# A change to a kernel

A Trainium2 kernel in raw Bass. Each change is traced through the code before it is run; then its result is given, and at the end why.

## The inputs

The reference program's inputs, by name, type and shape:

~~~text
L0_attn_x: float32 [8, 512, 256]
L0_attn_qkv_w: float32 [768, 256]
L0_attn_qkv_b: float32 [768]
L0_attn_w1w: float32 [64, 256]
L0_attn_w2w: float32 [64, 256]
L0_attn_r1w: float32 [64, 256]
L0_attn_r2w: float32 [64, 256]
L0_attn_memv_w: float32 [256, 256]
L0_attn_memv_b: float32 [256]
L0_attn_memg_w: float32 [16, 256]
L0_attn_memg_b: float32 [16]
L0_attn_mem_scale: float32 [16]
L0_attn_iter_mix: float32 []
L0_attn_out_w: float32 [256, 256]
L0_attn_out_b: float32 [256]
L0_attn_decay_logits: float32 [16]
L0_ffn_w1: float32 [4, 256, 1024]
L0_ffn_b1: float32 [4, 1024]
L0_ffn_w2: float32 [4, 1024, 256]
L0_ffn_b2: float32 [4, 256]
L0_ffn_wr: float32 [256, 4]
L0_ffn_br: float32 [4]
~~~

## The kernel

This version passes the check below. Parts that the changes do not touch are left out, as marked.

~~~python
from contextlib import ExitStack
import numpy as np
import concourse.bass as bass
from concourse import mybir
F32, F16, BF16, I32 = mybir.dt.float32, mybir.dt.float16, mybir.dt.bfloat16, mybir.dt.int32
ACT = mybir.ActivationFunctionType
ALU = mybir.AluOpType
AX = mybir.AxisListType
P = 128
B, T, D, H = 8, 512, 256, 16
DH = D // H
KC = D // P
C = T // P
NP2 = H // 2
# ... lines 15 to 24 left out
N = B * T
# ... lines 26 to 36 left out
def stages_of_a_step():
    shorter = {
        0: [("o_tokens", 0), ("o_tokens", 1), ("o_tokens", 2), ("memory_scores", 0), ("o_tokens", 3), ("values_in", 0)],
        1: [("memory_gates", 0), ("values_in", 1), ("lines_in", 0), ("values_in", 2), ("lines_in", 1), ("values_in", 3), ("z", 0), ("z", 1), ("lines_in", 2)],
        2: [("z", 2), ("lines_in", 3), ("z", 3), ("weights", 6), ("weights", 7), ("split", 0), ("z_rows", 0), ("z_rows", 1), ("z_rows", 2)],
        3: [("z_rows", 3), ("weights", 8), ("projection", 0), ("projection", 1), ("weights", 9), ("projection", 2), ("projection", 3), ("nothing", 0), ("layernorm", 0), ("weights", 10)],
        4: [("queries", 0), ("layernorm", 1), ("queries", 1), ("layernorm", 2), ("norms", 0), ("queries", 2), ("layernorm", 3)],
        5: [("layernorm", 4), ("queries", 3), ("layernorm", 5), ("layernorm", 6), ("layernorm", 7), ("weights", 11), ("weights", 12), ("nothing", 1)],
        6: [("first_weights", 0), ("normalise", 0), ("normalise", 1), ("normalise", 2), ("x1_rows", 0), ("x1_rows", 1), ("first_weights", 1), ("normalise", 3)],
        7: [("x1_rows", 2), ("x1_rows", 3), ("first_weights", 2), ("weights", 13)],
        8: [("logits", 0), ("memory", 0), ("memory", 1), ("first_weights", 3)],
        9: [("gates", 0), ("rank", 0), ("weights", 14), ("weights", 15), ("nothing", 2), ("nothing", 3), ("memory", 2), ("memory", 3)],
        10: [("first_weights", 4), ("memory", 4), ("first_weights", 5), ("maxima_rows", 0)],
# ... lines 50 to 53 left out
    maxima = {1: 3, 2: 5, 3: 6, 4: 2, 5: 3, 6: 6, 7: 5, 8: 5, 9: 3, 10: 2}
    order, piece, top = [], 0, 0
    for n in range(14):
        scores = [("scores", piece + q) for q in range((4, 4, 2)[n % 3] if n < 12 else 0)]
        piece += len(scores)
        tops = [("maxima", top + q) for q in range(maxima.get(n, 0))]
# ... lines 60 to 69 left out
    for h in range(H):
        order.insert(order.index(("maxima", h + 22)) + 1, ("flip", h))
    return order
class Count:
# ... lines 74 to 82 left out
    def value(self):
        return self.k * self.a + self.b
def value(i):
    return i.value() if isinstance(i, Count) else i
class Counter:
    def __init__(self, eng, apart=False):
        self.eng, self.apart, self.k, self.product, self.sums, self.turn = eng, apart, None, {}, [], 0
    def __call__(self, count):
        if isinstance(count, int):
            return count
        eng = self.eng
        assert count.a >= 0 and count.b >= 1
        if self.apart:
            eng.nop(nofuse=True)
# ... lines 97 to 99 left out
        if not self.sums:
            self.sums = [eng.alloc_register(f"{eng.engine.name}_sum{n}") for n in range(4)]
        if count.a not in self.product:
            self.product[count.a] = eng.alloc_register(f"{eng.engine.name}_times{count.a}")
        if count.a not in self.ready:
            self.ready.add(count.a)
            eng.reg_mul(self.product[count.a], eng.to_reg(count.k), count.a)
        self.turn += 1
        out = self.sums[self.turn % 4]
        eng.reg_add(out, self.product[count.a], count.b)
        return out
    def stand(self, i):
        if isinstance(i, Count):
            self.eng.nop(nofuse=True)
def attention_and_ffn(nc, x_tok, x_tr, w_proj, qk_bias, v_bias, mem_bias, gate_bias, mem_scale, iter_mix, decay_logits, w_out,
                      out_bias, w_route, b_route, w_1, b_1, w_2, b_2, out):
    ctx = ExitStack()
    with ctx:
        sb = lambda name, shape, dt: ctx.enter_context(nc.sbuf_tensor(name, shape, dt))
        ps = lambda name: ctx.enter_context(nc.psum_tensor(name, [P, 512], F32))
        sem = lambda name: ctx.enter_context(nc.semaphore(name))
        dram = lambda name, shape, dt: nc.dram_tensor(name, shape, dt, kind="Internal").ap()
        q_rows = dram("q_rows", (2, 33, NP2, T), F16)
        k_rows = dram("k_rows", (2, 33, NP2, T), F16)
# ... lines 124 to 136 left out
        arena_a = sb("arena_a", [P, 73728 // 4], F32)
        arena_b = sb("arena_b", [P, 59552 // 4], F32)
        q_st, k_st = [None, None], [None, None]
        q_st[0], at = carve(arena_a, 0, (NP2, T), F16)
        k_st[0], at = carve(arena_a, at, (2, NP2, T), F16)
        q_st[1], at = carve(arena_a, at, (NP2, T), F16)
        k_st[1], at = carve(arena_a, at, (2, NP2, T), F16)
        decay_t, at = carve(arena_a, at, (H, 2 * P), F32)
        mv_even, at = carve(arena_a, at, (C, D), F32)
        probs, after_probs = carve(arena_b, 0, (10, T), F32)
        w_stage, _ = carve(arena_b, 0, (KC, COL_END), F32)
        w_hi, at = carve(arena_b, after_probs, (KC, COL_END), F16)
        w_lo, at = carve(arena_b, at, (KC, COL_END), F16)
        x_f, at = carve(arena_b, at, (KC, T), F32)
# ... lines 151 to 154 left out
        qk_parts, at = carve(arena_b, at, (4, 2, T), F16)
        v_aug, at = carve(arena_b, at, (C, H, 32), F32)
# ... lines 157 to 163 left out
        at = 0
# ... lines 165 to 171 left out
        g_32, at = carve(arena_b, at, (4, ROWS), F32)
        base, at = carve(arena_b, at, (E, D), F32)
        c_all, at = carve(arena_b, at, (E, D), F32)
        assert at <= after_raw
        b2_all, at = carve(arena_b, after_raw, (E, D), F32)
        tau, at = carve(arena_b, at, (TABLE,), F32)
        over, at = carve(arena_b, at, (TABLE,), F32)
        in_expert, at = carve(arena_b, at, (TABLE,), F32)
        tokens_of, at = carve(arena_b, at, (TABLE,), F32)
        rows_to, at = carve(arena_b, at, (TABLE,), F32)
        past, at = carve(arena_b, at, (E - 1, TABLE,), F32)
        tab_f, at = carve(arena_b, at, (3, TABLE,), F32)
        tab_i, at = carve(arena_b, at, (2, TABLE,), I32)
        b1_now, at = carve(arena_b, at, (2, HC,), F32)
        gate_now, at = carve(arena_b, at, (2, 2,), F32)
        gate_part, at = carve(arena_b, at, (3, 2,), F32)
        token_now, at = carve(arena_b, at, (2, 2,), I32)
        c_sum, at = carve(arena_b, at, (D,), F32)
        bst_f, at = carve(arena_b, at, (BLOCKS, 6), F32)
        mean_var_f, at = carve(arena_b, at, (BLOCKS, 2), F32)
        rs_f, at = carve(arena_b, at, (4, BLOCKS), F32)
        shift_f, at = carve(arena_b, at, (BLOCKS,), F32)
        n_tok, at = carve(arena_b, at, (E,), I32)
        n_int, at = carve(arena_b, at, (E,), I32)
        starts, at = carve(arena_b, at, (E + 1,), F32)
        assert at <= 59552
        fin, at = carve(arena_a, 0, (BLOCKS, D), F32)
# ... lines 199 to 202 left out
        before = sb("before", [P, P], BF16)
# ... lines 204 to 249 left out
        flip = zs[:, 0, 0:P]
# ... lines 251 to 253 left out
        mean_var = sb("mean_var", [P, C, 2], F32)
        rs = sb("rs", [P, 4, C], F32)
        shift = sb("shift", [P, C], F32)
        h_tab = o_t[0:H, 0:2, :].rearrange("p a t -> p (a t)")[:, 0:P + T]
        h_tmp = sb("h_tmp", [H, 3], F32)
        h_rat = o_t[0:H, 2, :]
        lg = sb("lg", [P, C, E], F32)
        beaten = sb("beaten", [P, C, E, E], F32)
        place = sb("place", [P, C, E], F32)
        chosen = sb("chosen", [P, 2, C, E], F32)
        taken = sb("taken", [P, C, E], BF16)
        picked = sb("picked", [P, 2, C, E], F32)
        lk = sb("lk", [P, 2, C], F32)
        gk = sb("gk", [P, 2, C], F32)
        slot_f = sb("slot_f", [P, C, E], F32)
        slot_k = sb("slot_k", [P, 2, C], F32)
        slot_i = sb("slot_i", [P, 2, 2, C], I32)
        first_free = sb("first_free", [P, E], F32)
        token = sb("token", [P, C], F32)
        n_tiles = sb("n_tiles", [P, E], F32)
        count = sb("count", [P, E], F32)
        more = sb("more", [P, E], F32)
        less_tiles = sb("less_tiles", [P, E], F32)
        last_tile = sb("last_tile", [P, 1], F32)
        st_ps = [ps(f"st{n}") for n in range(2)]
        sm_ps = [ps(f"sm{n}") for n in range(3)]
        pv_ps = ps("pv")
        y_ps = [pv_ps, sm_ps[2]]
        ms_ps = [ps(f"ms{n}") for n in range(2)]
        flip_ready, flip_done = map(sem, ("flip_ready", "flip_done"))
        small_in, w_in, w_rest_in, const_in, act_const, w_hi_done, dve_const, decay_set, decay_chain, tab_out, tab_in, rows_init = map(sem, (
            "small_in", "w_in", "w_rest_in", "const_in", "act_const", "w_hi_done", "dve_const", "decay_set", "decay_chain", "tab_out", "tab_in", "rows_init"))
# ... lines 286 to 292 stand in the diff
        vm_ready, v_done, mv_done, ln_ready, ln_done = map(sem, (
            "vm_ready", "v_done", "mv_done", "ln_ready", "ln_done"))
        pool_chain, dve_chain_n, dve_chain_m, dve_chain_t, dve_chain_o, dve_chain_g, dve_chain_s = map(sem, (
            "pool_chain", "dve_chain_n", "dve_chain_m", "dve_chain_t", "dve_chain_o", "dve_chain_g", "dve_chain_s"))
        sq_done, ninv_done, outer_done, cs_ready, cs_read, memarg_done, memexp_done = map(sem, (
            "sq_done", "ninv_done", "outer_done", "cs_ready", "cs_read", "memarg_done", "memexp_done"))
        ot_ready, ot_read, z_done, zt_ready, zt_done, op_ready, y_done = map(sem, (
            "ot_ready", "ot_read", "z_done", "zt_ready", "zt_done", "op_ready", "y_done"))
        res_in = [sem(f"res_in{n}") for n in range(2)]
        bias_ready, bias_done, mvb_done, norm_ready = map(sem, ("bias_ready", "bias_done", "mvb_done", "norm_ready"))
        res_done, x1_done, x1_out_s, x1t_ready, x1t_done, lg_ready, lg_done = map(sem, (
# ... lines 304 to 310 stand in the diff
            "gb_done", "gb_hi_done", "gb_lo_done", "c_ready", "c_read", "base_done"))
        rows_x_in = [sem(f"rows_x_in{n}") for n in range(2)]
        xt_ready, xt_hi_s, xt_lo_s, row_info, u_ready, gelu_done, ghi_done, hid_done = map(sem, (
            "xt_ready", "xt_hi_s", "xt_lo_s", "row_info", "u_ready", "gelu_done", "ghi_done", "hid_done"))
        y_ready, y_read, yg_done, added, b1_set, f_chain = map(sem, ("y_ready", "y_read", "yg_done", "added", "b1_set", "f_chain"))
# ... lines 316 to 321 stand in the diff
        stages = stages_of_a_step()
        def run(mine, i, ab, c, t):
            at = i if isinstance(i, int) else None
            parts = {"maxima": ab, "maxima_rows": ab, "queries": ab, "split": ab, "flip": at == 0, "first_weights": at == B, "weights": at == B + 1, "nothing": at == B + 1}
            for stage in ("o_tokens", "memory_gates", "z", "z_rows", "projection", "layernorm", "normalise", "x1_rows", "logits", "gates", "rank"):
                parts[stage] = t
            parts["memory_scores"], parts["last_memory_scores"] = t and at != B + 1, at == B
            for stage, n in stages:
                if parts.get(stage, c) and stage in mine:
                    mine[stage](n)
        def schedule(eng, step):
            step(0, 0, True, False, False)
            step(1, 1, True, True, False)
            with eng.Fori(0, (B - 2) // 2) as k:
                step(Count(k, 2, 2), 0, True, True, True)
                step(Count(k, 2, 3), 1, True, True, True)
            step(B, 0, False, True, True)
            step(B + 1, 1, False, False, True)
        def ffn_schedule(eng, tile):
            tile(0, 0, True, False)
            tile(1, 1, True, True)
            tile(2, 0, True, True)
            with eng.Fori(0, (TILES - 3) // 2) as k:
                tile(Count(k, 2, 3), 1, True, True)
                tile(Count(k, 2, 4), 0, True, True)
            tile(TILES, TILES % 2, False, True)
        def place_of(n):
            return (n + C - 1) % C
        def of_pool(blocks):
            return [n for n in blocks if n % 4 == 3]
        def of_act(blocks):
            return [n for n in blocks if n % 4 != 3]
        def half(t):
            return t // 2 if isinstance(t, int) else Count(t.k, t.a // 2, t.b // 2)
        def u_bank(hc):
            return (st_ps[0], st_ps[1], sm_ps[0], sm_ps[1])[hc % 4]
        maxima_blocks = (((0, 3, 0),), ((1, 3, 0),), ((0, 2, 0), (0, 0, 3 * P)), ((1, 2, 0), (1, 0, 3 * P)), ((0, 1, 0), (1, 1, 2 * P)))
        def later(i, n):
            return (i if isinstance(i, int) else i.b) >= n
        @block.sync
        def _(sp):
            n_of = Counter(sp, apart=True)
            bc = lambda a, n: bass.AP(tensor=a.tensor, offset=0, ap=[[0, P], [1, n]])
            sp.dma_start(h_tmp[:, 0:1], decay_logits).then_inc(small_in, 16)
            sp.dma_start(alpha[:, 0:1], bc(iter_mix, 1)).then_inc(small_in, 16)
            def load_x(b):
                sp.dma_start(x_f[:, :, :], x_tr[:, bass.ds(value(b), 1), :, :].rearrange("p o k t -> p (o k) t")).then_inc(x_in, 16)
            load_x(0)
            sp.dma_start(w_stage[:, :, 0:COL_VM], w_proj[:, :, 0:COL_VM]).then_inc(w_in, 16)
            sp.dma_start(w_stage[:, :, COL_VM:], w_proj[:, :, COL_VM:]).then_inc(w_rest_in, 16)
            sp.dma_start(qk_b[:, :], qk_bias).then_inc(const_in, 16)
            sp.dma_start(v_b[:, :], v_bias).then_inc(const_in, 16)
            sp.dma_start(mem_b[:, :], bc(mem_bias, D)).then_inc(const_in, 16)
            sp.dma_start(gate_b[:, :], bc(gate_bias, H)).then_inc(const_in, 16)
            sp.dma_start(mem_s[:, :], bc(mem_scale, H)).then_inc(const_in, 16)
            sp.dma_start(out_b[:, :], bc(out_bias, D)).then_inc(const_in, 16)
            sp.dma_start(w_o[:, :, :], w_out).then_inc(const_in, 16)
            sp.dma_start(w_r[:, :, :], w_route).then_inc(const_in, 16)
            sp.dma_start(b_r[:, :], bc(b_route, E)).then_inc(const_in, 16)
            sp.dma_start(b1_all[:, :, :], b_1).then_inc(const_in, 16)
            sp.wait_ge(zeroed, 3)
            for p in range(2):
                sp.dma_start(q_rows[p, 32:33, :, :], q_st[1][0:1, :, :]).then_inc(rows_init, 16)
                sp.dma_start(k_rows[p, 32:33, :, :], q_st[1][32:33, :, :]).then_inc(rows_init, 16)
            def tables():
                sp.wait_ge(decay_chain, N_TABLES)
                sp.dma_start(decay_rows, h_tab).then_inc(tab_out, 16)
                sp.dma_start(ratio_rows, h_rat).then_inc(tab_out, 16)
                sp.wait_ge(tab_out, 32)
                sp.dma_start(decay_t[:, :, :], bass.AP(tensor=decay_rows.tensor, offset=1, ap=[[1, P], [P + T, H], [1, 2 * P]])).then_inc(tab_in, 16)
                sp.dma_start(delta[:, :], bass.AP(tensor=decay_rows.tensor, offset=2 * P, ap=[[0, P], [P + T, H], [1, 1]]),
                             allow_slow_non_contiguous=True).then_inc(tab_in, 16)
                for n in range(C):
                    sp.dma_start(ratio_t[:, :, place_of(n)], bass.AP(tensor=ratio_rows.tensor, offset=n * P, ap=[[1, P], [T, H]]),
                                 allow_slow_non_contiguous=True).then_inc(tab_in, 16)
                sp.wait_ge(fill_set, 2)
                for e in range(E):
                    sp.dma_start(slots[e * REGION:e * REGION + ROWS, :].rearrange("(m p) d -> p m d", p=P), fillers).then_inc(fill_out, 16)
                sp.dma_start(sums[N:N + ROWS, :].rearrange("(m p) d -> p m d", p=P), fillers[:, :, 0:D]).then_inc(fill_out, 16)
            def load_weights(m):
# ... lines 402 to 413 stand in the diff
                    for m in (0, 1):
                        load_weights(m)
                    sp.wait_ge(ln_ready, 4 * B)
                    sp.wait_ge(xlo_done, B + 1)
                    sp.wait_ge(x_in, 16 * (B + 2))
                    for m in range(4):
                        sp.wait_ge(rows_out[m], 32 * (B + 1))
                    sp.wait_ge(z_done, 4 * (B - 1))
                    for m in (2, 3, 4, 2 * E - 1):
# ... lines 423 to 446 stand in the diff
                    n_of.stand(i)
                    load_x(value(i + 2) % B)
                if t:
                    b = i - 2
                    sp.wait_ge(x1_done, n_of(4 * b + 4))
# ... lines 452 to 457 stand in the diff
                        load_weights(m)
                if ab:
# ... lines 460 to 468 stand in the diff
            sp.wait_ge(table_done, 2)
            def load_rows(t, par):
                first = sp.value_load(tab_i[0:1, 1, bass.ds(value(t), 1)], min_val=0, max_val=E * REGION - ROWS)
                sp.dma_start(rows_x[par], slots[bass.ds(first, ROWS), :].rearrange("(r p) d -> p r d", p=P)).then_inc(rows_x_in[par], 16)
            def tile(t, par, up, down):
                if up:
                    sp.wait_ge(xt_ready, n_of(t + 1))
                    sp.wait_ge(row_info, n_of(t + 1))
                    load_rows(t + 2, par)
            load_rows(0, 0)
            load_rows(1, 1)
            ffn_schedule(sp, tile)
            for n in range(2):
                sp.wait_ge(rows_x_in[n], 16 * ((TILES + 3 - n) // 2))
            sums_by_block = sums[0:N, :].rearrange("(c p) d -> p c d", p=P)
            out_by_block = out.rearrange("(c p) d -> p c d", p=P)
            sp.wait_ge(added, 32 * TILES)
            for g, (first, end) in enumerate(GROUPS):
                sp.dma_start(fin[:, first:end, :], sums_by_block[:, first:end, :]).then_inc(fin_in[g], 16)
            for first, end in GROUPS:
                sp.wait_ge(fin_done, len(of_act(range(end))))
                sp.wait_ge(fin_done_pool, len(of_pool(range(end))))
                sp.dma_start(out_by_block[:, first:end, :], fin[:, first:end, :]).then_inc(out_s, 16)
            sp.wait_ge(out_s, 16 * len(GROUPS))
        @block.gpsimd
        def _(pool):
            n_of = Counter(pool)
            pool.memset(ident[:, :], 0.0).then_inc(pool_chain, 1)
            pool.memset(mask_st[:, :], 0.0).then_inc(pool_chain, 1)
            pool.memset(mask_ts[:, :], 0.0).then_inc(pool_chain, 1)
            pool.wait_ge(pool_chain, 3)
            pool.affine_select(out=ident[:, :], in_=ident[:, :], compare_op=ALU.not_equal, fill=1.0, base=0,
                               pattern=[[-1, P]], channel_multiplier=1).then_inc(ident_set, 1)
            def split_x(b, par):
                pool.wait_ge(xhi_done, n_of(b + 1))
                pool.tensor_tensor(x_lo[par][:, :, 2:], x_f[:, :, :], x_hi[par][:, :, 2:], ALU.subtract).then_inc(xlo_done, 1)
            pool.memset(q_st[1][:, :, :].bitcast(F32), 0.0).then_inc(zeroed, 1)
            pool.memset(q_st[0][:, :, :].bitcast(F32), 0.0).then_inc(zeroed, 1)
            pool.wait_ge(zeroed, 2)
            split_x(0, 0)
            pool.wait_ge(xlo_done, 1)
            pool.memset(q_st[1][32:33, :, :], M_SCALE).then_inc(zeroed, 1)
            pool.wait_ge(zeroed, 3)
            pool.memset(k_st[0][:, :, :, :].bitcast(F32), 0.0).then_inc(zeroed, 1)
# ... lines 513 to 516 left out
            pool.memset(k_st[1][:, :, :, :].bitcast(F32), 0.0).then_inc(zeroed, 1)
# ... lines 518 to 528 left out
                    if min(2 * n, T - 1) - n <= 0:
                        break
                assert done == N_TABLES, done
            def later_constants():
                pool.memset(v_aug[:, :, :, :], 0.0).then_inc(route_set, 1)
                pool.memset(fillers, 0.0).then_inc(route_set, 1)
                pool.memset(before[:, :], 1.0).then_inc(route_set, 1)
                pool.memset(ones_b[:, :], 1.0).then_inc(route_set, 1)
                for e in range(E):
                    pool.memset(iota_e[:, e:e + 1], float(e)).then_inc(route_set, 1)
                    pool.memset(first_slot[:, e:e + 1], float(e * REGION + ROWS)).then_inc(route_set, 1)
                pool.iota(tile_no[:, :], [[1, TABLE]], base=0, channel_multiplier=0, allow_small_or_imprecise_dtypes=True).then_inc(route_set, 1)
                pool.iota(lane[:, :], [[P, C]], base=0, channel_multiplier=1, allow_small_or_imprecise_dtypes=True).then_inc(route_set, 1)
                pool.memset(beaten[:, :, :, :], 0.0).then_inc(route_set, 1)
                pool.memset(flip, 0.0).then_inc(route_set, 1)
                pool.wait_ge(route_set, 16)
                pool.affine_select(out=flip, in_=flip, compare_op=ALU.not_equal, fill=1.0, base=1 - P,
                                   pattern=[[1, P]], channel_multiplier=1).then_inc(route_set, 1)
                pool.memset(v_aug[:, :, :, DH:DH + 1], 1.0).then_inc(route_set, 1)
                pool.memset(fillers[:, :, D + 3:D + 4], -1.0).then_inc(fill_set, 1)
                pool.tensor_scalar(fillers[:, :, D:D + 1], lane[:, 0:2].unsqueeze(2), float(N), None, ALU.add).then_inc(fill_set, 1)
                pool.affine_select(out=before[:, :], in_=before[:, :], compare_op=ALU.is_ge, fill=0.0, base=-1,
                                   pattern=[[1, P]], channel_multiplier=-1).then_inc(route_set, 1)
                pool.tensor_copy(first_free[:, :], first_slot[:, :]).then_inc(route_set, 1)
                pool.tensor_copy(token[:, :], lane[:, :]).then_inc(route_set, 1)
            def load_residual(b, par):
                pool.dma_start(res_of[par][:, :, 0:D], x_tok[bass.ds(value(b), 1), :, :, :].rearrange("o p c d -> p (o c) d")).then_inc(res_in[par], 16)
            def step(i, par, ab, c, t):
                if c:
                    b = i - 1
                    N = 16
                    link = [0]
                    def chain(ins):
                        link[0] += 1
                        ins.then_inc(pool_chain, 1)
                        return 3 + N * b + link[0]
                    if ab:
                        split_x(i + 1, 1 - par)
                    pool.wait_ge(ln_done, n_of(4 * b + 4))
                    if later(i, 2):
                        pool.wait_ge(memarg_done, n_of(b))
                    flat = pts[:, :, :, :, :].rearrange("p a h c d -> p (a h c) d")
                    n = 2 * H * C
                    p1, p2 = flat[:, 0:n, :], flat[:, n:2 * n, :]
                    ta, tb, ln = (v[:, :, :, :].rearrange("p a l d -> p (a l) d") for v in (t1, t2, lines))
                    for at, first in ((0, 0), (3, 1), (5, 2)):
                        m = 3 - first
                        for dst, one, two in ((ta, p1, p2), (tb, p2, p1)):
                            seen = chain(pool.tensor_tensor(dst[:, :, at:at + m], two[:, :, first + 1:4],
                                                            one[:, :, first:first + 1].broadcast_to([P, n, m]), ALU.mult))
                    pool.wait_ge(pool_chain, n_of(seen))
                    seen = chain(pool.tensor_tensor(ln, ta, tb, ALU.subtract))
                    pool.wait_ge(pool_chain, n_of(seen))
                    seen = chain(pool.tensor_tensor(lines[:, 1, :, 1:5:3], t2[:, 1, :, 1:5:3], t1[:, 1, :, 1:5:3], ALU.subtract))
                    pool.wait_ge(pool_chain, n_of(seen))
                    pool.tensor_tensor(ta, ln, ln, ALU.mult).then_inc(sq_done, 1)
                    pool.wait_ge(ninv_done, n_of(b + 1))
                    if not later(i, 2):
                        pool.wait_ge(fill_out, 16 * (E + 1))
                    seen = chain(pool.tensor_tensor(t2[:, 0, :, :], lines[:, 0, :, :], ninv[:, 0, :].unsqueeze(2).broadcast_to([P, H * C, NL]), ALU.mult))
                    pool.wait_ge(pool_chain, n_of(seen))
                    if later(i, 2):
                        pool.wait_ge(cs_ready, n_of(6 * b))
                    by_line = lambda v: v[:, 0, :, :].rearrange("p (h c) a -> p h c a", c=C)
                    for c4 in range(C):
                        seen = chain(pool.tensor_tensor(outer[:, :, c4, :].rearrange("p h (a e) -> p h a e", a=NL),
                                                        by_line(lines)[:, :, c4, :].unsqueeze(3).broadcast_to([P, H, NL, NL]),
                                                        by_line(t2)[:, :, c4, :].unsqueeze(2).broadcast_to([P, H, NL, NL]), ALU.mult))
                    for dst, before_it, own in ((C, C - 1, 0), (C + 1, C, 1)):
                        pool.wait_ge(pool_chain, n_of(seen))
                        seen = chain(pool.tensor_tensor(outer[:, :, dst, :], outer[:, :, before_it, :],
                                                        delta[:, :].unsqueeze(2).broadcast_to([P, H, NL * NL]), ALU.mult))
                        pool.wait_ge(pool_chain, n_of(seen))
# ... lines 602 to 609 left out
                if c:
                    if not later(i, 2):
# ... lines 612 to 615 left out
                if t:
                    res = res_of[par]
                    pool.wait_ge(routed, n_of(i - 1))
                    n_of.stand(i)
# ... lines 620 to 623 left out
                    if ab:
# ... lines 625 to 627 left out
                        n_of.stand(i)
# ... lines 629 to 634 left out
            schedule(pool, step)
            def tile(t, par, up, down):
                if down:
                    for m in range(2):
                        pool.wait_ge(yg_done, n_of(2 * (t - 1) + m + 1))
                        if m == 0 and later(t, 2):
                            pool.wait_ge(added, n_of(32 * (t - 1)))
                        n_of.stand(t)
                        pool.indirect_dma_start(sums, bass.IndirectOffsetOnAxis(ap=token_now[:, 1 - par, m:m + 1], axis=0),
                                                y_out[1 - par][:, m, :], None, compute_op=ALU.add).then_inc(added, 16)
            pool.wait_ge(x1_out_s, 16 * B)
# ... lines 646 to 651 left out
        def _(act):
# ... lines 653 to 656 left out
            def split_x(a, par):
                act.wait_ge(x_in, n_of(16 * a + 16))
# ... lines 659 to 662 left out
            def weights(n):
# ... lines 664 to 667 left out
                if n == 6:
                    act.wait_ge(st_ready, 40 * B)
                act.activation(w_ffn[:, 2 * CHUNK * n:2 * CHUNK * n + CHUNK], raw_chunks(n)[:, 0, :], ACT.Copy, scale=W_SCALE).then_inc(whi_done, 1)
            def queries(a, m):
                act.wait_ge(qk_ready, n_of(4 * a + m + 1))
                if later(a, 1):
                    act.wait_ge(rows_out[m], n_of(32 * a))
                act.activation(qk_parts[:, m, 0, :], ms_ps[m % 2][:, :], ACT.Identity, bias=qk_b[:, m:m + 1]).then_inc(qk_hi, 1)
            def step(i, par, ab, c, t):
                def split_next(_):
                    if later(i, 1):
                        act.wait_ge(ln_ready, n_of(4 * i))
                    split_x(i + 1, 1 - par)
                def values_in(n):
                    b = i - 1
                    act.wait_ge(vm_ready, n_of(4 * b + n + 1))
                    if n == 0 and not later(i, 2):
                        act.wait_ge(route_set, 21)
                    if n == 0 and later(i, 2):
# ... lines 687 to 706 left out
                def lines_out(n):
                    b = i - 1
                    if n == 0 and later(i, 2):
# ... lines 710 to 716 left out
                def exps(piece):
                    b, g, q = i - 1, piece // 10, piece % 10
                    cls = min(q // 4, 2)
                    n = 3 * g + cls
                    act.wait_ge(st_ready, n_of(40 * b + piece + 1))
                    if q % 4 == 0 and (n >= 3 or later(i, 2)):
                        act.wait_ge(pv_done, n_of(12 * b + n - 2))
                    act.activation(probs[:, q, :], st_ps[piece % 2][:, :], ACT.Exp, scale=SCORE_SCALE).then_inc(exp_done, 1)
                def o_out(n):
# ... lines 726 to 729 left out
                    if g == 0 and later(i, 2):
# ... lines 731 to 735 left out
                def maxima_rows(_):
                    for p in range(2):
                        act.wait_ge(mt_ready, n_of(2 * i + p + 1))
                        if p == 0 and later(i, 1):
# ... lines 740 to 744 left out
                run({"first_weights": weights, "weights": weights, "split": split_next, "values_in": values_in, "normalise": normalise,
                     "queries": lambda m: queries(i + 1, m), "flip": flip_out, "z_rows": z_rows, "x1_rows": x1_rows, "lines_in": lines_out,
                     "scores": exps, "values": o_out, "gates": gate_exps, "maxima_rows": maxima_rows,
                     "memory_gates": memory_gates}, i, ab, c, t)
# ... lines 749 to 751 left out
            for m in range(4):
                queries(0, m)
# ... lines 754 to 757 left out
            schedule(act, step)
            act.activation(gelu_warm[:, :], gb[:, 0:1], ACT.Gelu)
            def rows_high(t, par):
                act.wait_ge(xt_ready, n_of(t + 1))
                if later(t, 2):
                    act.wait_ge(u_ready, n_of(HC * (t - 1)))
                act.activation(xt_hi[par], ms_ps[0][:, :].rearrange("p (k t) -> p k t", k=KC), ACT.Copy).then_inc(xt_hi_s, 1)
            def tile(t, par, up, down):
                if up:
                    act.wait_ge(b1_set, n_of(t + 1))
                    for hc in range(HC):
                        act.wait_ge(u_ready, n_of(HC * t + hc + 1))
                        if hc >= 4 or later(t, 1):
# ... lines 771 to 782 left out
        def _(pe):
# ... lines 784 to 786 left out
            def queries_and_keys(a, par, m, out):
# ... lines 788 to 791 left out
                last.then_inc(qk_ready, 1)
            def step(i, par, ab, c, t):
                if not later(i, 2):
                    reader = [(qk_lo, 4 * i + 3), (qk_lo, 4 * i + 4)]
# ... lines 796 to 807 left out
                def next_queries(m):
                    if m == 0:
                        pe.wait_ge(xlo_done, n_of(i + 2))
                    queries_and_keys(i + 1, 1 - par, m, bank(m % 2, qk_lo, 4 * (i + 1) + m + 1))
# ... lines 812 to 821 left out
                def scores(piece):
                    b, g, q = i - 1, piece // 10, piece % 10
                    ks, qs = k_st[1 - par], q_st[1 - par]
                    if piece == 0:
                        pe.wait_ge(mrow_in, n_of(32 * b + 32))
                        if not later(i, 2):
                            pe.wait_ge(flip_done, H)
                    if piece >= 2 or later(i, 2):
                        pe.wait_ge(exp_done, n_of(40 * b + piece - 1))
                    out = st_ps[piece % 2]
                    if q < 4:
                        blocks = [(4 * g + q, 0, 0)]
                    elif q < 8:
                        blocks = [(4 * g + q - 4, 1, 0), (4 * g + q - 4, 3, 3 * P)]
                    else:
                        blocks = [(4 * g + 2 * q - 16, 2, 0), (4 * g + 2 * q - 15, 2, 2 * P)]
                    for m, (h, s, at) in enumerate(blocks):
                        width = T - s * P
                        pe.matmul(out[:, at:at + width], ks[:, h % 2, h // 2, s * P:(s + 1) * P], qs[:, h // 2, s * P:T],
                                  start=m == 0, stop=False, skip_group_check=True)
                        last = pe.matmul(out[:, at:at + P], ident_b[:, :], mask_st[:, :], start=False, stop=True, skip_group_check=True)
                    last.then_inc(st_ready, 1)
                def values(n):
                    b, g, cls = i - 1, n // 3, n % 3
                    pe.wait_ge(exp_done, n_of(40 * b + 10 * g + (4, 8, 10)[cls]))
                    if n == 0:
                        pe.wait_ge(v_done, n_of(4 * b + 4))
                        if not later(i, 2):
                            pe.wait_ge(bias_done, 1)
                    if cls == 0 and (g >= 1 or later(i, 2)):
                        pe.wait_ge(o_evac, n_of(4 * b + g))
                    out = pv_ps
                    for s, at in (((0, 0),), ((1, 0), (3, 3 * P)), ((2, 0),))[cls]:
                        for hl in range(4):
                            slot, col = (hl, 0) if cls == 0 else (4 + hl, at) if cls == 1 else (8 + hl // 2, 2 * P * (hl % 2))
                            width = T - s * P
                            last = pe.matmul(out[32 * hl:32 * hl + 32, s * P:T], v_aug[:, s, 4 * g + hl, :], probs[:, slot, col:col + width],
                                             start=cls == 0, stop=cls == 2, skip_group_check=True)
                    last.then_inc(pv_done, 1)
# ... lines 861 to 869 stand in the diff
                        pe.wait_ge(mrow_done, n_of(2 * i - 2 + piece))
                    for m, (p, tile, at) in enumerate(maxima_blocks[piece % 5]):
                        width = (tile + 1) * P
                        last = pe.matmul(sm_ps[piece % 3][:, at:at + width], qs[:, j, tile * P:(tile + 1) * P], ks[:, p, j, 0:width],
                                         start=m == 0, stop=True, skip_group_check=True)
                    last.then_inc(sm_ready, 1)
                def flip_decays(h):
                    pe.wait_ge(tab_in, 16 * N_TAB_IN)
                    pe.wait_ge(route_set, 21)
                    if h >= 2:
                        pe.wait_ge(flip_done, h - 1)
                    pe.matmul(st_ps[h % 2][:, 0:2 * P], flip, decay_t[:, h, :], start=True, stop=True).then_inc(flip_ready, 1)
                def maxima_to_rows(_):
                    pe.wait_ge(sm_read, n_of(40 * i + 40))
                    for p in range(2):
                        pe.transpose(sm_ps[1 + p][0:32, 0:P], maxes[:, 32 * p:32 * p + 32], ident[:, :]).then_inc(mt_ready, 1)
                def memory(q):
                    b = i - 1
                    if q == 0:
                        pe.wait_ge(outer_done, n_of(b + 1))
                    out = bank(q % 2, cs_read, 6 * b + q + 1)
                    size = C * NL * NL
                    for hl, h in enumerate(range(3 * q, min(3 * q + 3, H))):
                        pe.matmul(out[:, hl * size:(hl + 1) * size], decay_t[:, h, 0:P], outer[:, h, 0:C, :].rearrange("p c e -> p (c e)"),
                                  start=hl == 0, stop=False, skip_group_check=True)
                        last = pe.matmul(out[:, hl * size:(hl + 1) * size - NL * NL], decay_t[:, h, P:2 * P],
                                         outer[:, h, C - 1:C + 2, :].rearrange("p c e -> p (c e)"), start=False, stop=True, skip_group_check=True)
                    last.then_inc(cs_ready, 1)
                def o_to_tokens(n):
                    b = i - 2
                    if n == 0:
                        pe.wait_ge(o_evac, n_of(4 * b + 4))
# ... lines 902 to 955 left out
                run({"nothing": expert_of_nothing, "queries": next_queries, "flip": flip_decays, "values_in": values_in, "lines_in": lines_in, "z_rows": z_to_rows,
                     "projection": output_projection, "x1_rows": x1_to_rows, "logits": route, "rank": rank, "scores": scores,
                     "values": values, "maxima": maxima, "maxima_rows": maxima_to_rows, "memory": memory, "o_tokens": o_to_tokens}, i, ab, c, t)
            pe.wait_ge(xlo_done, 1)
            for m in range(4):
                if m >= 2:
                    pe.wait_ge(qk_lo, m - 1)
# ... lines 963 to 969 left out
            schedule(pe, step)
            def rows_of(t, par):
                pe.wait_ge(rows_x_in[par], n_of(16 * half(t) + 16))
                if later(t, 1):
# ... lines 974 to 978 left out
            def tile(t, par, up, down):
                def first_layer(hc):
                    if hc >= 4 or later(t, 1):
# ... lines 982 to 990 left out
                def second_layer(hc):
                    if hc == 0 and later(t, 3):
# ... lines 993 to 1009 left out
                for hc in range(HC):
                    if up and hc == 4:
                        pe.reg_load(expert_regs[2], tab_i[0:1, 0, bass.ds(value(t + 1), 1)])
# ... lines 1013 to 1024 left out
        def _(dve):
# ... lines 1026 to 1068 left out
            def weights(n):
# ... lines 1070 to 1073 left out
            def queries(a, m):
                dve.wait_ge(qk_hi, n_of(4 * a + m + 1))
                dve.scalar_tensor_tensor(qk_parts[:, m, 1, :], ms_ps[m % 2][:, :], qk_b[:, m:m + 1], qk_parts[:, m, 0, :],
                                         ALU.add, ALU.subtract).then_inc(qk_lo, 1)
            def step(i, par, ab, c, t):
# ... lines 1079 to 1092 left out
                def layernorm_1(part):
                    b = i - 2
                    if part == 0:
# ... lines 1096 to 1098 left out
                        for n in range(C):
                            dve.wait_ge(dve_chain_t, n_of(NT * b + n + 1))
                            n_of.stand(b)
# ... lines 1102 to 1144 left out
                def place_rows(_):
# ... lines 1146 to 1162 left out
                    dve.tensor_reduce(slot_k[:, :, :], picked[:, :, :, :], AX.X, ALU.add).then_inc(slot_done, 1)
                    dve.wait_ge(slot_done, n_of(b + 1))
                    dve.tensor_copy(slot_i[:, par, :, :], slot_k[:, :, :]).then_inc(routed, 1)
                    assert rl[0] == NR, rl
                def maxima(piece):
                    dve.wait_ge(sm_ready, n_of(40 * i + piece + 1))
                    n_of.stand(i)
                    for m, (p, tile, at) in enumerate(maxima_blocks[piece % 5]):
                        width = (tile + 1) * P
                        col = 32 * p + 4 * (piece // 5) + tile
                        last = dve.tensor_tensor_reduce(junk[:, piece % 3, at:at + width], sm_ps[piece % 3][:, at:at + width], mask_ts[:, T - width:T],
                                                        1.0, NEG, ALU.add, ALU.max, maxes[:, col:col + 1])
                    last.then_inc(sm_read, 1)
                def norms(_):
# ... lines 1177 to 1179 left out
                    if not later(i, 2):
# ... lines 1181 to 1263 left out
                run({"first_weights": weights, "weights": weights, "queries": lambda m: queries(i + 1, m), "projection": residual,
                     "layernorm": layernorm_1, "logits": choose, "rank": place_rows, "norms": norms, "maxima": maxima, "memory": memory,
                     "memory_scores": lambda _: memory_scores(i - 2), "memory_gates": gates,
                     "last_memory_scores": lambda _: memory_scores(i - 1), "o_tokens": o_out, "z": z}, i, ab, c, t)
            for m in range(4):
                queries(0, m)
# ... lines 1270 to 1273 left out
            schedule(dve, step)
# ... lines 1275 to 1337 left out
            def expert_of(t):
                return bass.ds(dve.value_load(tab_i[0:1, 0, bass.ds(value(t), 1)], min_val=0, max_val=E - 1), 1)
            def bias_for(t, par):
                if later(t, 2):
# ... lines 1342 to 1346 left out
            def tile(t, par, up, down):
                def row_gates():
                    dve.wait_ge(rows_x_in[par], n_of(16 * half(t) + 16))
                    x, at = rows_x[par], bass.ds(value(t), 1)
                    if later(t, 2):
# ... lines 1352 to 1361 left out
                if up:
                    for hc in range(HC):
                        if hc == 0 and later(t, 2):
# ... lines 1365 to 1375 left out
                if down:
                    dve.wait_ge(y_ready, n_of(t))
                    if later(t, 3):
# ... lines 1379 to 1425 left out
def lay_out(i):
    import numpy as np
    x = np.asarray(i["L0_attn_x"])
    head = lambda s, p: np.concatenate([np.arange(DH) + s * D + (2 * j + p) * DH for j in range(NP2)])
    order = np.concatenate([head(s, p) for s in (0, 1) for p in (0, 1)])
# ... lines 1431 to 1434 left out
    return {
        "x_tok": x.reshape(B, C, P, D).transpose(0, 2, 1, 3), "x_tr": x.reshape(B, T, KC, P).transpose(3, 0, 2, 1),
# ... lines 1437 to 1446 left out
def kernel(**inputs):
# ... lines 1448 to 1459 left out
    return result.results[0]["out"].reshape(B, T, D)
~~~

## The check

Each version is built for the chip and then run in the instruction-level simulator with its race detector on. The run must end, and the outputs must be finite and agree with the reference within bounds. A version can fail by a data race, a semaphore race, a deadlock, NaN or inf, wrong values, a read of memory that it has not written, or a refusal by the build. The simulator fills memory that was never written with NaN and refuses most reads of bytes that still belong to an earlier tile.

## Change 1, to the kernel above

~~~diff
--- before.py
+++ after.py
@@ -286,7 +286,8 @@
         ident_set, masks_set, zeroed, route_set, fill_set, fill_out = map(sem, (
             "ident_set", "masks_set", "zeroed", "route_set", "fill_set", "fill_out"))
         x_in, xhi_done, xlo_done = map(sem, ("x_in", "xhi_done", "xlo_done"))
-        qk_ready, qk_hi, qk_lo, rows_in = map(sem, ("qk_ready", "qk_hi", "qk_lo", "rows_in"))
+        qk_ready, qk_hi, qk_lo = map(sem, ("qk_ready", "qk_hi", "qk_lo"))
+        rows_in = [sem(f"rows_in{m}") for m in range(2)]
         rows_out = [sem(f"rows_out{m}") for m in range(4)]
         sm_ready, mt_ready, sm_read, mrow_done, mrow_in = map(sem, ("sm_ready", "mt_ready", "sm_read", "mrow_done", "mrow_in"))
         st_ready, exp_done, pv_done, o_evac = map(sem, ("st_ready", "exp_done", "pv_done", "o_evac"))
@@ -304,7 +305,7 @@
             "res_done", "x1_done", "x1_out_s", "x1t_ready", "x1t_done", "lg_ready", "lg_done"))
         rank_in, rank_ready, rank_read, gate_arg, gate_exp, routed, scattered, lg_chain = map(sem, (
             "rank_in", "rank_ready", "rank_read", "gate_arg", "gate_exp", "routed", "scattered", "lg_chain"))
-        slot_done = sem("slot_done")
+        slot_done, key_const = map(sem, ("slot_done", "key_const"))
         raw_in = [sem(f"raw_in{m}") for m in range(2 * E)]
         whi_done, wlo_done, ffn_const, table_done = map(sem, ("whi_done", "wlo_done", "ffn_const", "table_done"))
         gb_done, gb_hi_done, gb_lo_done, c_ready, c_read, base_done = map(sem, (
@@ -316,6 +317,8 @@
         fin_in = [sem(f"fin_in{n}") for n in range(len(GROUPS))]
         fin_stats, fin_chain, fin_done, fin_done_pool, out_s = map(sem, ("fin_stats", "fin_chain", "fin_done", "fin_done_pool", "out_s"))
         N_CONST_IN = 10
+        N_ROWS_IN = 10
+        JH = NP2 // 2
         N_TAB_IN = 2 + C
         N_TABLES = 2 * (T - 1).bit_length()
         block = ctx.enter_context(nc.Block())
@@ -402,12 +405,32 @@
                 sp.dma_start(raw_chunks(2 * m, 2), (w_1, w_2)[m % 2][m // 2]).then_inc(raw_in[m], 16)
             def rows_to_dram(a):
                 if later(a, 1):
-                    sp.wait_ge(rows_in, n_of(128 * a))
+                    for half_in in rows_in:
+                        sp.wait_ge(half_in, n_of(16 * N_ROWS_IN * a))
                 for m in range(4):
                     sp.wait_ge(qk_lo, n_of(4 * a + m + 1))
                     rows, order = ((q_rows, (1, 0)), (k_rows, (0, 1)))[m // 2]
                     for n, part in enumerate(order):
                         sp.dma_start(rows[m % 2, 16 * n:16 * n + 16, :, :].rearrange("d j t -> j d t"), qk_parts[:, m, part, :]).then_inc(rows_out[m], 16)
+            def const_row_of_keys(par):
+                sp.wait_ge(zeroed, 4 + par)
+                for p in range(2):
+                    sp.dma_start(k_st[par][64 * p + 48:64 * p + 49, p], k_rows[p, 32:33]).then_inc(key_const, 16)
+            def rows_from_dram(a, par, m):
+                js = slice(JH * m, JH * m + JH)
+                if later(a, 2):
+                    sp.wait_ge(st_ready, n_of(40 * (a - 2) + 20 * m + 20))
+                if m == 0:
+                    for n in range(4):
+                        sp.wait_ge(rows_out[n], n_of(32 * a + 32))
+                n_of.stand(a)
+                for p in range(2):
+                    q, k = q_st[par][64 * p:64 * p + 49], k_st[par][64 * p:64 * p + 49, p]
+                    sp.dma_start(q[0:32, js], q_rows[p, 0:32, js]).then_inc(rows_in[m], 16)
+                    sp.dma_start(q[32:48, js], q_rows[p, 16:32, js]).then_inc(rows_in[m], 16)
+                    sp.dma_start(q[48:49, js], q_rows[p, 32:33, js]).then_inc(rows_in[m], 16)
+                    sp.dma_start(k[0:16, js], k_rows[p, 0:16, js]).then_inc(rows_in[m], 16)
+                    sp.dma_start(k[16:48, js], k_rows[p, 0:32, js]).then_inc(rows_in[m], 16)
             def step(i, par, ab, c, t):
                 if isinstance(i, int) and i == B:
                     sp.wait_ge(st_ready, 40 * (B - 1))
@@ -423,24 +446,6 @@
                         load_weights(m)
                     sp.dma_start(b2_all, bass.AP(tensor=b_2.tensor, offset=0, ap=[[0, P], [D, E], [1, D]])).then_inc(ffn_const, 16)
                 if ab:
-                    if not later(i, 2):
-                        sp.wait_ge(zeroed, 4 + i)
-                    if not later(i, 1):
-                        sp.wait_ge(rows_init, 64)
-                    if later(i, 2):
-                        sp.wait_ge(st_ready, n_of(40 * (i - 1)))
-                    for m in range(4):
-                        sp.wait_ge(rows_out[m], n_of(32 * i + 32))
-                        n_of.stand(i)
-                        p = m % 2
-                        if m < 2:
-                            q = q_st[par][64 * p:64 * p + 49]
-                            sp.dma_start(q[0:32], q_rows[p, 0:32]).then_inc(rows_in, 16)
-                            sp.dma_start(q[32:49], q_rows[p, 16:33]).then_inc(rows_in, 16)
-                        else:
-                            k = k_st[par][64 * p:64 * p + 49, p]
-                            sp.dma_start(k[0:16], k_rows[p, 0:16]).then_inc(rows_in, 16)
-                            sp.dma_start(k[16:49], k_rows[p, 0:33]).then_inc(rows_in, 16)
                     if not later(i, 1):
                         tables()
                     sp.wait_ge(xlo_done, n_of(i + 2))
@@ -452,6 +457,9 @@
                     sp.dma_start(sums[bass.ds(value(b * T), T), :].rearrange("(c p) d -> p c d", p=P), res_of[par][:, :, 0:D]).then_inc(x1_out_s, 16)
                 if ab:
                     rows_to_dram(i + 1)
+                    if not later(i, 1):
+                        const_row_of_keys(1)
+                    rows_from_dram(i + 1, 1 - par, 0)
                 if isinstance(i, int) and i == B:
                     sp.wait_ge(cs_ready, 6 * B)
                     for m in (5, 6):
@@ -460,9 +468,14 @@
                     sp.wait_ge(mrow_done, n_of(2 * i + 2))
                     for p in range(2):
                         sp.dma_start(q_st[par][64 * p + 48:64 * p + 49, :, :].rearrange("o j (c t) -> o (j c) t", t=P), max_row[:, p, :]).then_inc(mrow_in, 16)
+                    rows_from_dram(i + 1, 1 - par, 1)
             sp.wait_ge(xlo_done, 1)
             load_x(1)
             rows_to_dram(0)
+            sp.wait_ge(rows_init, 64)
+            const_row_of_keys(0)
+            for m in range(2):
+                rows_from_dram(0, 0, m)
             schedule(sp, step)
             sp.wait_ge(scattered, 128 * B)
             sp.wait_ge(fill_out, 16 * (E + 1))
@@ -861,9 +874,13 @@
                 def maxima(piece):
                     ks, qs, j = k_st[par], q_st[par], piece // 5
                     if piece == 0:
-                        pe.wait_ge(rows_in, n_of(128 * i + 128))
+                        pe.wait_ge(rows_in[0], n_of(16 * N_ROWS_IN * (i + 1)))
                         if not later(i, 1):
                             pe.wait_ge(masks_set, 2)
+                        if not later(i, 2):
+                            pe.wait_ge(key_const, 32 * i + 32)
+                    if piece == 20:
+                        pe.wait_ge(rows_in[1], n_of(16 * N_ROWS_IN * (i + 1)))
                     if piece >= 3:
                         pe.wait_ge(sm_read, n_of(40 * i + piece - 2))
                     elif piece and later(i, 1):
~~~

### Trace

1. The hunks in order.
- `rows_in` becomes two semaphores, one per half of the pair index j.
- `key_const` is new.
- `N_ROWS_IN = 10` and `JH = 4` are new.
- `rows_to_dram` waits on both halves at 160a.
- `const_row_of_keys` writes row 48 of `k_st` once per buffer, and `rows_from_dram` loads half m of `q_st`/`k_st`.
- The old load in the step is removed, with its waits on `zeroed`, `rows_init`, `st_ready` and `rows_out`.
- New loads for batch i+1 stand after `rows_to_dram(i + 1)` and after the `mrow_in` DMAs. A prologue loads batch 0.
- PE's `maxima` waits on `rows_in[0]`, `key_const` and, at piece 20, `rows_in[1]`.

2. Increment counts. In `rows_from_dram`, p runs over 0 and 1 with five DMAs each, so ten DMAs of 16 give 160 per half per batch. `16 * N_ROWS_IN * (i + 1)` is 160 for batch 0, 640 for batch 3 and 1280 for batch 7. The counts agree.

3. Coverage. The q rows 0:32, 32:48 and 48:49 replace 0:32 and 32:49. Row 48 still comes from `q_rows[p, 32:33]`. The k rows 0:16 and 16:48 come from the same sources as before, and row 48 comes from `k_rows[p, 32:33]` through `key_const`. No later load touches k row 48, so the constant survives. Every row that the matmuls read has a writer.

4. Does the half wait free the right columns? Half 0 of batch a waits for `st_ready` at 40(a-2)+20. Pieces 0..19 are g = 0 and 1, heads 0..7, hence `h // 2` = 0..3, which is `js` 0:4. Half 1 waits for 40(a-2)+40, all 40 pieces. For a=2 the values are 20 and 40; for a=5, 140 and 160. On the maxima side j = piece // 5, so piece 20 is the first with j=4. The earlier maxima of batch a-2 precede its scores through `mrow_done` and `mrow_in`. This closes.

5. Is q row 48 hit by two writers? The `mrow_in` DMAs of batch a-2 finish before scores piece 0, because PE waits `mrow_in` at 32b+32. The new zero row for batch a waits on later scores. Within step i, the mrow DMA writes `q_st[par]` and the loads write `q_st[1 - par]`. That DMA also waits `mrow_done`, which follows all maxima, including piece 20 and its `rows_in[1]` wait. Closed.

6. Initial memory. Before batch 0, SP waits `rows_init` at 64 and `zeroed` at 4, which covers `k_st[0]` and both `q_st`. Before batch 1 it waits `zeroed` at 5, which covers `k_st[1]`. The `rows_init` reads of `q_st[1]` are complete before it is overwritten. Closed by `sp.wait_ge(rows_init, 64)`.

7. Can `key_const` reach 32 from mixed increments? Buffer 1's DMAs follow `rows_to_dram(1)`, which waits `qk_lo` up to 8. Those queries are issued by PE in group 4 of step 0. The first maxima, where PE waits `key_const` at 32, come in group 1 (`maxima = {1: 3, ...}`). PE has therefore passed its wait before buffer 1's increments begin. For i=1 the target of 64 is the full total. Likewise batch i+1's `rows_in` increments follow SP's own wait at 160(i+1) on both halves. No semaphore race appears here.

8. Deadlock. In step i SP needs `st_ready` at 40(i-1)+20 before it sends the mrow DMA of batch i. Scores of batch i-1 need the `mrow_in` of step i-1, and maxima of batch i need loads issued in step i-1. At i=0 there is no `st_ready` wait. No cycle is seen in the printed lines.

9. The last trips. `ab` is true for i = 0..7, since `schedule` gives step B `False`. The old code loaded batch i in step i, thus 0..7. The new code loads batch i+1, thus 1..8, plus batch 0 in the prologue. At i=7, par=1, `rows_from_dram(8, 0, 0)` and `rows_from_dram(8, 0, 1)` write `q_st[0]` and `k_st[0]`. Source data exist: `rows_to_dram(8)` ran, and the waits are `rows_out` 288 and `st_ready` 260 and 280. These twenty DMAs are new and their data are not used.

10. Who waits for those twenty? `rows_in` would reach 1440. The largest wait in `rows_to_dram` is a=8, at 1280. The largest in `maxima` is i=7, at 1280. The block of step B waits `st_ready`, `ln_ready`, `xlo_done`, `x_in`, `rows_out` at `32 * (B + 1)` and `z_done`; none is `rows_in`. A left-out wait on `rows_in` is not possible under the old form, because the name is now a list and the diff changes each of its uses. Their completion is unobserved.

11. Is that memory reused? `arena_a` begins with `q_st[0]`, 8·512·2 = 8192 bytes, then `k_st[0]`, 16384 bytes, so bytes 0..24575. `fin` is carved at offset 0 of `arena_a` and holds `BLOCKS` × 256 floats; with 4096 tokens in blocks of 128, that is 32 blocks and 32768 bytes. The DMAs into `fin[:, first:end, :]` therefore overwrite the bytes that the batch-8 loads write. They wait only on `added`, `scattered`, `fill_out` and the `rows_x_in` waits.

12. Does being on SP's queue order them? The Trainium skill's page "DMA: Bandwidth & Descriptors" states that two DMAs through the same queue are not ordered in their writes, and that only the full completion semaphore shows the data landed. `rows_out` at 288 covers the DRAM writes before the loads, not the loads. The queue alone does not order the pair.

13. An earlier meeting is likely. Act's `weights(n)` writes `w_ffn` and at n=6 waits `st_ready` at 40B, as if chunks from 6 on replace buffer 1 while chunks 0..5, made in step B, replace buffer 0. The carve of `w_ffn` is left out, so this stays an inference. It would put Act's writes against the same loads even sooner.

14. Weighing. Halves, counts, constants and progress hold. The batch-8 loads into `q_st[0]`/`k_st[0]` have no waiter, and `arena_a` offset 0 is rewritten afterwards. This is likely met on every schedule as an unordered write pair. The forecast is a data race found by the detector at the reuse of `arena_a`.

Verdict before the run: it fails with a data race (chance of passing: 9 in 100).

### Result

The version failed with a data race.

~~~text
RaceCondition: Single-core race (core 0)
WRITE(arena_a) without proper synchronization with prior op WRITE(arena_a) that updates rows_in0 to 1344, but this WRITE only waited on rows_in0 >= 1280. Both are SDMA packets (numbered per (queue, engine) ring, over the whole run, in the order their producers registered them): prior is packets on HWDGE queue of SP (qSPDynamicHW) engines 0,1,2,3,4,5,6,7,8,9,10,11,12,13,14,15 (#300 on engine 0); current is packets on HWDGE queue of SP (qSPDynamicHW) engines 0,1,2,3,4,5,6,7,8,9,10,11,12,13,14,15 (#319 on engine 0): the two DMAs spray these bytes over their engines differently (or the simulator d [cut]
Prior Instruction I-396 :  SP DMACopy out=[dt.float16@arena_a_set+4096:[[36864, 16], [1, 2048]]] in=[dt.float16@k_rows_set:[[4096, 16], [1, 2048]]] queue=qSPDynamicHW mode=Copy oob_is_err=True cce_op=AluOpType.bypass single_packet=False ant_dge_precooked=True  update:S[rows_in0]+=16
Current Instruction I-425 :  SP DMACopy wait:S[st_ready]>=280 out=[dt.float32@arena_a_set+2048:[[18432, 128], [1, 2048]]] in=[dt.float32@w_1_set:[[2048, 128], [1, 2048]]] queue=qSPDynamicHW mode=Copy oob_is_err=True cce_op=AluOpType.bypass single_packet=False ant_dge_precooked=True  update:S[raw_in0]+=16
~~~

## Trying a fix

Steps 9 and 10 found it: rows_in0 at 1344 is batch 8's fourth load into k_st[0], past the highest wait, 1280. Current is load_weights(0) in step B, after st_ready 280, earlier than step 11's fin. Both halves need a wait for 1440 there. The message is cut.

~~~diff
--- before.py
+++ after.py
@@ -435,4 +435,6 @@
                 if isinstance(i, int) and i == B:
                     sp.wait_ge(st_ready, 40 * (B - 1))
+                    for half_in in rows_in:
+                        sp.wait_ge(half_in, 16 * N_ROWS_IN * (B + 1))
                     for m in (0, 1):
                         load_weights(m)
~~~

Nine load rounds of 160 give exactly 1440 on each semaphore, so SP passes only when all twenty spare loads have landed. Every later SP load, fin included, follows. The loads depend on nothing issued after the wait, so no cycle arises. Act's writes to reused bytes are likely ordered through raw_in, but those lines are left out; that and a fault hidden later in the run are the remaining risks. Chance of passing: 88 in 100.

The patched version passed the check.

The run confirms that waiting for 1440 on both halves closes the race and that the check finds no second fault behind it; the patched version was not run on a chip. The fault is cured. Given up is some overlap: `load_weights(0)` and `load_weights(1)` now wait for batch 8's twenty useless loads, which remain. In "batch 8's fourth load into k_st[0]", it is the fourth load of half 0, but the first into `k_st[0]`. The forecast's word on Act's writes and `raw_in` is a guess at left-out lines.

## Why change 1 failed

The deciding rule is in the message and in the Trainium skill's "DMA: Bandwidth & Descriptors": the queue alone does not order the writes of two DMAs on it; a wait on the first one's completion semaphore does. Before the change the last loads were those of batch 7, into the other buffer. Batch 0 to 6 loads had long been waited for, so the scores of batch 6, the count that step B waits for, were the last use of this buffer. A chip can be harmed (not run): the half-1 loads wait for that same count and are issued just ahead of the weights, so a late packet could overwrite them.

The trace in hindsight. The forecast was right. Steps 9 and 10 decided it: batch 8's twenty loads have no waiter. Step 12's queue rule matches the message.

The partner reported is neither of those named. Step 11 took the `fin` loads, far later, on an inferred block count. Step 13 guessed Act's `w_ffn` writes from a left-out carve. The message shows SP's own `load_weights(0)`.

Step 11 is false in "They wait only on `added`, `scattered`, `fill_out` and the `rows_x_in` waits": `table_done`, `xt_ready` and `row_info` also stand before them on SP, besides the waits of the steps. Step 7 is inexact in "Those queries are issued by PE in group 4 of step 0": `("queries", 3)`, which `qk_lo` at 8 needs, stands in group 5. That is later still, so its conclusion holds.

The patched version keeps the half counts and `key_const` of steps 2 and 7 unchanged, which settles them for the checker.

To carry over. When a load is moved one iteration ahead, check the last trip: find who waits for the extra load, and what next overwrites its buffer, including DMAs from the same queue.
